# A change to a kernel

A Trainium2 kernel in raw Bass. Each change is traced through the code before it is run; then its result is given, and at the end why.

## The inputs

From the reference program:

~~~python
kernel_name = 'mk_prb_d1_jaxref_r8_047af4'
~~~

The reference program's inputs, by name, type and shape:

~~~text
L0_attn_x: float32 [2, 1024, 128]
L0_attn_qkv_w: float32 [384, 128]
L0_attn_qkv_b: float32 [384]
L0_attn_out_w: float32 [128, 128]
L0_attn_out_b: float32 [128]
L0_ffn_ew: float32 [6, 3]
L0_ffn_act_w: float32 [6]
L0_ffn_We: float32 [20, 128, 128]
L0_ffn_be: float32 [20, 128]
L0_ffn_Wq: float32 [6, 128, 128]
L0_ffn_Wk: float32 [6, 128, 128]
L0_ffn_Wv: float32 [6, 128, 128]
L0_ffn_Wo: float32 [6, 128, 128]
L0_ffn_ln_g: float32 [128]
L0_ffn_ln_b: float32 [128]
~~~

## The kernel

This version passes the check below. Parts that the changes do not touch are left out, as marked.

~~~python
import concourse.bass as bass
from concourse import mybir
from contextlib import ExitStack
F32 = mybir.dt.float32
BF16 = mybir.dt.bfloat16
ACT = mybir.ActivationFunctionType
ALU = mybir.AluOpType
AX = mybir.AxisListType
D = 128
NB, S = 2, 1024
T = NB * S
TT = T // 128
TB = S // 128
CH = 512
NCH = S // CH
HA, DA = 16, 8
HB, DB = 8, 16
NODES, PREV = 6, 5
UP = 8
RING = 4
STAGES = 4
KROW = 96
MROW = KROW
KALL = KROW + 3
STRIP = 32
GQ = 256
VW = 32
# ... lines 28 to 31 left out
Q_ROWS = [(0, 3, 1), (3, 6, 2), (4, 5, 1)]
K_ROWS = [(2, 5, 1), (1, 6, 4), (0, 1, 1)]
# ... lines 34 to 67 left out
NODE_AT = {(4, 4): ("node", 0), (4, 6): ("node", 1)}
PREP_AT = {(1, 1): ("k", 0), (1, 5): ("k", 1), (5, 1): ("q", 0), (5, 5): ("q", 1),
           (6, 1): ("v", 0), (6, 5): ("v", 1)}
PREP_A_AT = {(2, 2): ("k", 0), (3, 2): ("k", 1), (4, 2): ("q", 0), (5, 2): ("q", 1),
# ... lines 72 to 79 stand in the diff
TIMES = {"A0": 1, "AL": NB * HA // UP - 2, "AZ": 1, "B0": 1, "BL": (NODES - 1) * NB, "BE": 1, "T": 1}
EXTRA = {"A0": START_AT, "AL": {}, "AZ": PREP_A_AT, "B0": PREP_AT, "BL": {**NODE_AT, **PREP_AT},
         "BE": {**XA_AT, **FIN_AT}, "T": {}}
PREPARES = ("AZ", "B0", "BL")
CUT_AT = {**{k: {} for k in ("A0", "AL", "BE", "T")}, "AZ": {3: [0], 4: [1], 5: [2], 6: [3]},
# ... lines 85 to 124 left out
N_CONST = 12 + 2 * RING
# ... lines 126 to 130 left out
    which = kind_at(kind, k, 2)
# ... lines 132 to 134 left out
def dual_attention_kernel(nc, x, w_qk, w_va, w_oa, b_a, out_b, cos, sin, ew, act_w, we_t, we_q,
                          be, wq, wk, wv, wo, ln_g, ln_b, out):
    ctx = ExitStack()
    with ctx:
# ... lines 139 to 144 left out
        qk_dram = {"A": nc.dram_tensor("dram_qk_a", (2, 6, NB * HA * DA, S), BF16).ap(),
                   "B": nc.dram_tensor("dram_qk_b", (2, 6, NB * HB * DB, S), BF16).ap()}
        raw_dram = {"A": nc.dram_tensor("dram_raw_a", (NB * HA, 128, GQ), F32).ap(),
                    "B": nc.dram_tensor("dram_raw_b", (NB * HB, 128, GQ), F32).ap()}
        rec_dram = {"A": nc.dram_tensor("dram_rec_a", (NB, HA, S), F32).ap(),
                    "B": nc.dram_tensor("dram_rec_b", (NB, HB, S), F32).ap()}
        srcT = sb("srcT", [128, NODES * T])
        xtok = sb("xtok", [128, TT * D])
        qs = [sb(f"qs{s}", [128, S], BF16) for s in range(RING)]
        ks = [sb(f"ks{s}", [128, S], BF16) for s in range(RING)]
        vs = [sb(f"vs{s}", [128, TB, VW]) for s in range(RING)]
# ... lines 156 to 169 left out
        full = [sb(f"full{s}", [128, CH]) for s in range(STAGES)]
        parts = [sb(f"parts{s}", [128, 3, CH], BF16) for s in range(STAGES)]
# ... lines 172 to 178 left out
        ident = sb("ident", [128, 128])
        ident_h = sb("ident_h", [128, 128], BF16)
        pick_sum = sb("pick_sum", [128, 128])
        mask_q = sb("mask_q", [128, S])
        mask_k = sb("mask_k", [128, 128], BF16)
        ones_row = sb("ones_row", [1, 128])
        ewb = sb("ewb", [128, NODES * 3])
        actb = sb("actb", [128, NODES])
        be_sb = sb("be_sb", [128, NODES * 3])
# ... lines 188 to 193 left out
        mv = sb("mv", [128, TT * 2])
        rstd = sb("rstd", [128, TT])
        power = sb("power", [128, TT])
        zeros = sb("zeros", [128, CH])
        fin = sb("fin", [128, T])
        raw_w = srcT[:, 2 * T:5 * T]
        we_t_sb = raw_w[:, 0:NODES * 3 * D]
        we_q_sb = raw_w[:, NODES * 3 * D:NODES * 4 * D]
        w4_sb = raw_w[:, NODES * 4 * D:NODES * 8 * D]
        xn = fin
        exps = {"B": probs, "A": probs + [rec_b]}
        s1 = [pb(f"s1_{n}", [128, S]) for n in range(2)]
# ... lines 206 to 218 stand in the diff
         parts_done, v_ready, node_ready, vsrc_in, sums_in, ctx_in, rec_ready, rec_out, rec_in, ctx_ready, spread_ps, last_norm, last_in, last_ctx, xa_ps,
         xa_done, fin_ps, fin_sb, fin_stats, fin_pow, out_ready, stored) = [sem(n) for n in sems.split()]
        x_in = [sem(f"x_in{n}") for n in range(NB)]
        qk_in = [sem(f"qk_in{n}") for n in range(RING)]
        mrow_in = [sem(f"mrow_in{n}") for n in range(RING)]
# ... lines 224 to 229 stand in the diff
            if isinstance(value, int) and value <= 0:
                return
            eng.wait_ge(s, value)
        def walk(phase):
            phase("A0", 0, 0, 0)
# ... lines 235 to 251 left out
        def _(sp):
            xt = x.rearrange("(t p) d -> p t d", p=128)
            def load_x(h):
                sp.dma_start(xtok[:, h * S:(h + 1) * S].rearrange("p (t d) -> p t d", d=D),
                             xt[:, h * TB:(h + 1) * TB, :]).then_inc(x_in[h], 16)
# ... lines 257 to 260 left out
            sp.dma_start(table[:, 0:S], cos).then_inc(wa_in, 16)
            sp.dma_start(table[:, S:2 * S], sin).then_inc(wa_in, 16)
            sp.dma_start(w_a[:, 4 * D:5 * D], w_va).then_inc(wa_in, 16)
            sp.dma_start(w_a[:, 5 * D:6 * D], w_oa).then_inc(wa_in, 16)
            sp.dma_start(row_o[:, :], out_b).then_inc(wa_in, 16)
            sp.dma_start(ewb[:, :], ew.partition_broadcast(128)).then_inc(wb_in, 16)
            sp.dma_start(actb[:, :], act_w.partition_broadcast(128)).then_inc(wb_in, 16)
            sp.dma_start(be_sb[:, :], be).then_inc(wb_in, 16)
            sp.dma_start(we_t_sb, we_t).then_inc(wb_in, 16)
            sp.dma_start(we_q_sb.rearrange("p (n d) -> p n d", n=NODES),
                         we_q.rearrange("n p d -> p n d")).then_inc(wb_in, 16)
            for n, w in enumerate((wq, wk, wv, wo)):
                sp.dma_start(w4_sb[:, n * NODES * D:(n + 1) * NODES * D].rearrange("p (n d) -> p n d", n=NODES),
                             w.rearrange("n p d -> p n d")).then_inc(wb_in, 16)
            sp.dma_start(lng[:, :], ln_g.partition_broadcast(128)).then_inc(wb_in, 16)
            sp.dma_start(lnb[:, :], ln_b.partition_broadcast(128)).then_inc(wb_in, 16)
            def write_parts(which, n, rows, op, w, done, parts_ready, only=(0, 1, 2)):
                for part in only:
                    lo, hi, step = (Q_ROWS, K_ROWS)[op][part]
                    groups = len(range(lo, hi, step))
                    sp.wait_ge(*parts_ready[part])
                    sp.dma_start(qk_dram[which][op, lo:hi:step, rows, w * CH:(w + 1) * CH
                                                ].rearrange("r p s -> p r s"),
                                 parts[n % STAGES][:, part:part + 1, :].broadcast_to([128, groups, CH])
                                 ).then_inc(done, 16)
            def write_a(n, only=(0, 1, 2)):
# ... lines 287 to 298 stand in the diff
                which = "B" if kind[0] == "B" or (kind, k) == ("AZ", UP) else "A"
                row = 0 if (kind, k) == ("AZ", UP) else head_row(kind, r, k, b)
                dims, slot = (DA, DB)[which == "B"], k % RING
                if k < UP:
                    need(sp, pv_done, added(kind, r, k - RING))
                else:
                    need(sp, written, 4 * 3 * 16 * PREPS.after(kind, r))
                for op, dst in ((0, qs[slot]), (1, ks[slot])):
# ... lines 307 to 315 stand in the diff
                sp.dma_start(out.rearrange("(t p) d -> p t d", p=128)[:, t0:t0 + tiles, :],
                             fin[:, t0 * D:(t0 + tiles) * D].rearrange("p (t d) -> p t d", d=D)).then_inc(stored, 16)
            def norm_batches(kind, b):
                return {"B0": [0, 1], "BL": [b], "BE": [0], "T": [1]}.get(kind, [])
            def normed(kind):
                which, heads, width = ("A", HA, DA) if kind == "B0" else ("B", HB, DB)
                return which, heads, heads - (kind == "T"), width
            def read_before(kind, r, b, which_of, what):
                which, heads, some, width = normed(kind)
                cols = heads * S // 128
                for n in which_of:
                    batch = norm_batches(kind, b)[n]
# ... lines 328 to 411 left out
            for n in range(2):
                sp.wait_ge(ctx_out[n], 16 * (UP // 2 * (NB * HA // UP + NODES * NB) - n))
            sp.wait_ge(written, 4 * 3 * 16 * NODES * NB)
            sp.wait_ge(rec_out, 16 * NORMS.after("T", 0))
        @block.gpsimd
        def _(pool):
            pl = nc.gpsimd
            pl.memset(ident[:, :], 0.0).then_inc(pool_const, 1)
            pl.memset(mask_q[:, :], 0.0).then_inc(pool_const, 1)
            pl.memset(mask_k[:, :], 0.0).then_inc(pool_const, 1)
            pool.wait_ge(pool_const, 3)
            pl.affine_select(out=ident[:, :], in_=ident[:, :], pattern=[[-1, 128]], compare_op=ALU.not_equal,
                             fill=1.0, base=0, channel_multiplier=1).then_inc(pool_const, 1)
# ... lines 425 to 430 stand in the diff
                                 power[:, n * TB:(n + 1) * TB], ALU.pow).then_inc(ln_pow, 1)
            pl.affine_select(out=mask_q[:, S - 128:S], in_=mask_q[:, S - 128:S], pattern=[[-1, 128]],
# ... lines 433 to 440 stand in the diff
                             compare_op=ALU.not_equal, fill=1.0, base=-LROW, channel_multiplier=1
                             ).then_inc(pool_const, 1)
# ... lines 443 to 451 stand in the diff
                pl.tensor_tensor(parts[n % STAGES][:, 2, :], full[n % STAGES][:, :], parts[n % STAGES][:, 1, :],
                                 ALU.subtract).then_inc(a_low, 1)
            def deviations(n):
                t0, tiles = FINISH[n]
                pool.wait_ge(fin_stats, n + 1)
                pl.tensor_tensor(rstd[:, t0:t0 + tiles], rstd[:, t0:t0 + tiles], power[:, t0:t0 + tiles], ALU.pow
                                 ).then_inc(fin_pow, 1)
            def rest(n):
                pool.wait_ge(rope_hi, n + 1)
                pl.tensor_tensor(full[n % STAGES][:, :], full[n % STAGES][:, :], parts[n % STAGES][:, 0, :],
                                 ALU.subtract).then_inc(rope_res, 1)
            rest(0)
# ... lines 464 to 471 stand in the diff
                    u = UP * ph + k
                    if kind_at(kind, k, 1):
                        v, nm, mp = u - 1, neg_max[(k - 1) % 2], mparts[(k - 1) % 2]
                        pool.wait_ge(max_done, MAXIMA.before(kind, r) + (steps_before(kind, k, 0) if k else 0))
                        need(pool, mt_ready, v - 1)
                        pl.tensor_tensor(mp[:, 0:TB], nm[:, :], zeros[:, 0:TB], ALU.add).then_inc(max_parts, 1)
                        pool.wait_ge(max_parts, 4 * v + 1)
                        pl.tensor_tensor(mres[:, :], nm[:, :], mp[:, 0:TB], ALU.subtract).then_inc(max_parts, 1)
                        pool.wait_ge(max_parts, 4 * v + 2)
                        pl.tensor_tensor(mp[:, TB:2 * TB], mres[:, :], zeros[:, 0:TB], ALU.add).then_inc(max_parts, 1)
                        pool.wait_ge(max_parts, 4 * v + 3)
                        pl.tensor_tensor(mp[:, 2 * TB:3 * TB], mres[:, :], mp[:, TB:2 * TB],
                                         ALU.subtract).then_inc(max_parts, 1)
                    if kind != "T":
                        which = kind[0]
                        dims = (DA, DB)[which == "B"]
                        batch = {"A0": 0, "AL": r, "AZ": 1, "B0": 0, "BL": b * -1 + 1, "BE": 1}[kind]
                        head = {"AL": (r * -1 + 1) * UP, "AZ": UP}.get(kind, 0) + k
                        need(pool, pv_done, added(kind, r, k - RING))
                        if kind in ("A0", "AL") and k == 0:
                            pool.wait_ge(va_sb, TT // 4 if kind == "AL" else TB // 4)
                        if which == "B":
                            pool.wait_ge(v_ready, NCH * PREPS.before(kind, r))
                        src = (vtok_a, vtok_b)[which == "B"][:, :].rearrange("p (t d) -> p t d", d=D)
# ... lines 496 to 502 stand in the diff
                                         ).then_inc(x_ready, 1)
                    if kind == "A0" and 2 <= k < 2 + 2 * NCH:
                        n = 2 * NCH + k - 2
                        rest(n)
                        low_part(n)
                    if kind == "A0" and k == UP - 1:
                        pool.wait_ge(comp_sb, 3 * NODES)
                        pool.wait_ge(bias_used, 2)
                        pl.tensor_copy(cur[:, 0:2 * D], comp[:, 0:2 * D]).then_inc(cur_ready, 1)
                        pl.tensor_copy(cur_bias[:, 0:2], bias_b[:, 0:2]).then_inc(cur_ready, 1)
                    if kind == "BL" and k == 0:
# ... lines 514 to 518 left out
                        pl.tensor_copy(cur_bias[:, 0:2], bias_b[:, bass.ds(c * 3, 2)]).then_inc(cur_ready, 1)
                        pl.tensor_copy(cur_bias[:, 2:3], bias_b[:, bass.ds(c * 3 - 1, 1)]).then_inc(cur_ready, 1)
# ... lines 521 to 531 left out
                    for n in CUT_AT[kind].get(k, []):
# ... lines 533 to 535 left out
                        pl.tensor_tensor(p[:, 0, :], f[:, :], zeros[:, :], ALU.add).then_inc(parts_done, 1)
                        pool.wait_ge(parts_done, 4 * g + 1)
                        pl.tensor_tensor(f[:, :], f[:, :], p[:, 0, :], ALU.subtract).then_inc(parts_done, 1)
                        pool.wait_ge(parts_done, 4 * g + 2)
                        pl.tensor_tensor(p[:, 1, :], f[:, :], zeros[:, :], ALU.add).then_inc(parts_done, 1)
                        pool.wait_ge(parts_done, 4 * g + 3)
                        pl.tensor_tensor(p[:, 2, :], f[:, :], p[:, 1, :], ALU.subtract).then_inc(parts_done, 1)
# ... lines 543 to 546 left out
        def _(act):
            def transposed(g):
                act.wait_ge(xt_ps, g + 1)
                nc.scalar.copy(srcT[:, g * CH:(g + 1) * CH], half[g]).then_inc(xt_sb, 1)
            def high_part(n):
                act.wait_ge(rope_full, n + 1)
                need(act, a_written[n % STAGES], 3 * 16 * (n // STAGES))
                nc.scalar.copy(parts[n % STAGES][:, 0, :], full[n % STAGES][:, :]).then_inc(rope_hi, 1)
            def middle_part(n):
                act.wait_ge(rope_res, n + 1)
                nc.scalar.copy(parts[n % STAGES][:, 1, :], full[n % STAGES][:, :]).then_inc(rope_mid, 1)
            def values_a(g):
                act.wait_ge(va_ps, g + 1)
                nc.scalar.copy(vtok_a[:, g * CH:(g + 1) * CH], half[2 + g]).then_inc(va_sb, 1)
            def products(n):
# ... lines 562 to 583 stand in the diff
                for k in range(STEPS[kind]):
                    u = UP * ph + k
                    for i in range(TURNS[kind]):
                        if i == MT_SLOT[which_turns(kind)] + 1 and kind_at(kind, k, 1):
                            act.wait_ge(mt_ready, u)
                            need(act, mrow_in[(k - 3) % RING], 16 * (2 * ph + (k - 3) // RING + 1)
                                 if kind_at(kind, k, 3) else 0)
                            nc.scalar.copy(mrows[(k - 1) % 2][:, :], misc_rows).then_inc(mrow_sb, 1)
                        which = kind_at(kind, k, 2)
                        j = step_at(kind, which, i)
                        if j is not None:
# ... lines 595 to 598 left out
                            for n, (lo, hi) in enumerate(pieces(which, j)):
                                bank = (piece_no(kind, k, j) + n) % 2
# ... lines 601 to 603 left out
                        if i == 0 and kind_at(kind, k, 3):
                            act.wait_ge(pv_done, added(kind, r, k - 3))
                            need(act, ctx_out[(k - 3) % 2], 16 * ((UP // 2) * ph + (k - 3) // 2))
                            nc.scalar.copy(csb[(k - 3) % 2][:, :], cps[:, 0:GQ]).then_inc(ctx_sb, 1)
                        if kind == "A0" and 2 <= k < 2 + 2 * NCH and i == 1:
                            high_part(2 * NCH + k - 2)
                        if kind == "A0" and 2 <= k < 2 + 2 * NCH and i == 3:
                            middle_part(2 * NCH + k - 2)
                        done = (k, i - 1) if i else (k - 1, TURNS[kind] - 1)
# ... lines 613 to 619 stand in the diff
                    act.wait_ge(fin_ps, w + 1)
                    nc.scalar.copy(fin[:, w * CH:(w + 1) * CH], misc[:, :]).then_inc(fin_sb, 1)
            walk(phase)
            for w in range(NCH):
                act.wait_ge(fin_ps, NCH + w + 1)
                nc.scalar.copy(fin[:, S + w * CH:S + (w + 1) * CH], (misc, s2[0])[w][:, :]).then_inc(fin_sb, 1)
        @block.vector
        def _(dve):
            ve = nc.vector
            order = [0]
            def after(ins):
                order[0] += 1
                ins.then_inc(dve_order, 1)
                dve.wait_ge(dve_order, order[0])
            def moments(src, t0, tiles):
                for t in range(t0, t0 + tiles):
                    last = ve.bn_stats(stats[:, 6 * t:6 * t + 6], src[:, t * D:(t + 1) * D])
                after(last)
                for t in range(t0, t0 + tiles):
# ... lines 639 to 654 stand in the diff
                n, h = m // 2, m % 2
                w, op = n // 2 % NCH, n % 2
                dve.wait_ge(rot_ps, m + 1)
                need(dve, rope_full, n)
                ve.scalar_tensor_tensor(rope[h][:, :], bank[:, :], bias_a[:, 2 * op + h:2 * op + h + 1],
                                        table[:, h * S + w * CH:h * S + (w + 1) * CH], ALU.add, ALU.mult
                                        ).then_inc(rot_done, 1)
                if h:
                    dve.wait_ge(rot_done, m + 1)
                    need(dve, a_low, n - STAGES + 1)
                    ve.tensor_tensor(full[n % STAGES][:, :], rope[0][:, :], rope[1][:, :], ALU.add
                                     ).then_inc(rope_full, 1)
            dve.wait_ge(wa_in, 16 * 6)
            for n in range(2 * NCH):
                for h in range(2):
# ... lines 670 to 677 stand in the diff
                ve.tensor_scalar(comp[:, (5 * n + 3) * D:(5 * n + 4) * D], w4_sb[:, (3 * NODES + n) * D:(3 * NODES + n + 1) * D],
                                 actb[:, n:n + 1], None, ALU.mult)
                last = ve.tensor_scalar(comp[:, (5 * n + 4) * D:(5 * n + 5) * D], we_q_sb[:, n * D:(n + 1) * D],
                                        ewb[:, 3 * n:3 * n + 1], None, ALU.mult)
            last.then_inc(wo_ready, 1)
            def biases(w):
                dve.wait_ge(bias_ps, w + 1)
                if w == 0:
                    ve.tensor_tensor(vbias[:, :], misc[:, 0:3 * NODES], ewb[:, :], ALU.mult).then_inc(bias_used, 1)
                    dve.wait_ge(bias_used, 1)
                    after(ve.tensor_copy(bias_b[:, :], vbias[:, :]))
                    after(ve.tensor_tensor(bias_b[:, 2:3 * NODES:3], be_sb[:, 0:3 * NODES:3], ewb[:, 0:3 * NODES:3],
                                           ALU.mult))
                elif w == 1:
                    ve.tensor_tensor(bias_b[:, 2:3 * NODES:3], misc[:, 0:NODES], bias_b[:, 2:3 * NODES:3],
                                     ALU.add).then_inc(bias_used, 1)
                elif w == 2:
                    ve.tensor_tensor(row_o[:, :], misc[0:1, 0:128], row_o[:, :], ALU.add)
# ... lines 696 to 702 stand in the diff
                moments(fin, t0, tiles)
                ve.tensor_scalar_add(rstd[:, t0:t0 + tiles], mv[:, 2 * t0 + 1:2 * (t0 + tiles):2], EPS_B
                                     ).then_inc(fin_stats, 1)
            def finish(n):
                t0, tiles = FINISH[n]
                dve.wait_ge(fin_pow, n + 1)
                for t in range(t0, t0 + tiles):
                    last = ve.tensor_scalar(fin[:, t * D:(t + 1) * D], fin[:, t * D:(t + 1) * D], mv[:, 2 * t:2 * t + 1],
# ... lines 711 to 715 left out
                ve.tensor_tensor(fin[:, cols], fin[:, cols], xtok[:, cols], ALU.add).then_inc(out_ready, 1)
            def take_projection(kind, r, c, b, ph, what, w):
                dve.wait_ge(prep_ps, PREP_STEPS.before(kind, r) + prep_no(kind, what, w))
                if what == "v":
                    need(dve, vs_ready, UP * ph)
                    ve.tensor_copy(vtok_b[:, bass.ds(b * TB * D + w * CH, CH)], misc[:, :]).then_inc(v_ready, 1)
# ... lines 722 to 731 left out
            def phase(kind, r, c, b):
# ... lines 733 to 736 left out
                for k in range(STEPS[kind]):
                    u = UP * ph + k
                    for i in range(TURNS[kind]):
                        if kind != "T":
# ... lines 741 to 744 left out
                            for t, lo, hi in query_tiles(kind[0], i):
                                scores, peak = s1[n % 2][:, lo:hi], neg_max[k % 2][:, t:t + 1]
                                if kind[0] == "A":
                                    last = ve.tensor_tensor_reduce(
                                        out=scores, in0=scores, in1=mask_q[:, S - hi + lo:S], scale=-1.0,
                                        scalar=-MASKED, op0=ALU.add, op1=ALU.min, accum_out=peak)
                                else:
                                    last = ve.tensor_reduce(peak, scores, AX.X, ALU.max, negate=True)
                            last.then_inc(max_done, 1)
                        if NORMS.per[kind] and (k, i) == ((2, 7) if kind in ("BL", "BE", "T") else (SPREAD_AT[kind], 0)):
                            dve.wait_ge(sums_in, 16 * NORMS.after(kind, r))
                            cols = (HA if kind == "B0" else HB) * S // 128
                            rows = 128 - (kind == "T") * S // cols
                            for n in range(NORMS.per[kind]):
# ... lines 759 to 766 stand in the diff
                            take_projection(kind, r, c, b, ph, what, g)
                        if what == "xa":
                            dve.wait_ge(x_ready, 1)
                            dve.wait_ge(xa_ps, g + 1)
                            ve.tensor_tensor(xtok[:, g * CH:(g + 1) * CH], misc[:, :], xtok[:, g * CH:(g + 1) * CH],
# ... lines 772 to 775 left out
            ve.tensor_tensor(csb[1][:, :], csb[1][:, :], vsrc[:, 0:GQ], ALU.mult).then_inc(last_norm, 1)
# ... lines 777 to 788 left out
        def _(pe):
            te = nc.tensor
            def mm(dst, lhsT, rhs, start=True, stop=True):
                return te.matmul(dst, lhsT, rhs, start=start, stop=stop)
            def mm_strips(dst, lhsT, rhs, start=True, stop=True):
                for c0 in range(0, 128, STRIP):
                    last = te.matmul(dst[c0:c0 + STRIP, :], lhsT[:, c0:c0 + STRIP], rhs, start=start, stop=stop,
# ... lines 796 to 808 stand in the diff
            def values_a(g, bank):
                for t in range(4):
                    last = mm(bank[:, t * D:(t + 1) * D], srcT[:, (4 * g + t) * D:(4 * g + t + 1) * D],
# ... lines 812 to 831 stand in the diff
                if m == 7:
# ... lines 833 to 848 stand in the diff
                        last = mm(misc[:, n:n + 1], comp[:, (5 * n + 3) * D:(5 * n + 4) * D],
                                  vbias[:, 3 * n + 2:3 * n + 3])
                elif w == 2:
                    mm(misc[0:1, 0:128], bias_a[:, 4:5], w_a[:, 5 * D:6 * D])
                    last = mm(misc[0:1, 128:256], bias_b[:, 3 * NODES - 1:3 * NODES], ident[:, :])
                else:
# ... lines 855 to 864 stand in the diff
                if i == 0:
                    need(pe, ctx_sb, u)
                    pe.wait_ge(vs_ready, u + 1)
                for j, at, q0 in key_tiles(which, i):
                    blocks = exps[which][i % N_PROBS[which]].rearrange("p (t n) -> p t n", n=128)
                    for g in range(S // GQ):
# ... lines 871 to 873 left out
                        first, step = at // 128 + mine[0] - q0 // 128, mine[-1] - mine[0] or 1
                        last = te.matmul(cps[g * VW:(g + 1) * VW, GQ - 128 * len(mine):GQ], vs[k % RING][:, j, :],
# ... lines 876 to 878 left out
                last.then_inc(pv_done, 1)
            def release(kind, r, what, w):
                preps = PREPS.before(kind, r)
                if what == "mt":
                    return mrow_sb, UP * PHASES.before(kind, r) + w
                if what == "node":
                    return node_ready, 2 * NODE_PHASES.before(kind, r) + w + 1
                if what in ("q", "k"):
# ... lines 887 to 894 stand in the diff
                uses = sorted(uses + [(*at, 1, *v) for at, v in EXTRA[kind].items()])
                n = [x[:3] for x in uses].index((k, i, int(extra)))
                if n:
                    need(pe, *release(kind, r, *uses[n - 1][3:]))
                else:
                    need(pe, mrow_sb, UP * PHASES.before(kind, r) - 1)
            def extra(kind, r, c, b, what, w):
# ... lines 902 to 908 left out
                elif what in ("q", "k"):
# ... lines 910 to 914 left out
                    mm_strips(misc[:, :], cur[:, op * D:(op + 1) * D], srcT[:, bass.ds(at, CH)]).then_inc(prep_ps, 1)
                elif what == "v":
                    pe.wait_ge(vsrc_in, 16 * PREPS.after(kind, r))
                    for t in range(4):
                        last = mm_strips(misc[:, t * D:(t + 1) * D], vsrc[:, w * CH + t * 128:w * CH + (t + 1) * 128],
                                  comp[:, bass.ds(c * 5 * D + 2 * D, D)])
# ... lines 921 to 926 stand in the diff
                elif what == "va":
                    values_a(w, misc)
                elif what == "xa":
                    pe.wait_ge(ctx_ready, NB)
                    for t in range(4):
                        at = 4 * w // TB * S + block_column("A", (4 * w + t) % TB)
                        last = mm_strips(misc[:, t * D:(t + 1) * D], ctx_a[:, at:at + 128], w_a[:, 5 * D:6 * D])
                    last.then_inc(xa_ps, 1)
# ... lines 935 to 937 left out
            def last_node(batch, w, bank, terms):
                at = (5 * (NODES - 1)) * D
                for t in range(4 * w, 4 * w + 4):
# ... lines 941 to 946 left out
                    if "context" in terms:
                        last = mm_strips(dst, ctx_b[:, tok], comp[:, at + 3 * D:at + 4 * D], start=False,
                                  stop="skip" in terms or t % 4 == 3)
                if "context" in terms:
                    last.then_inc(fin_ps, 1)
            def score_piece(kind, r, k, j, n):
                which = kind_at(kind, k, 2)
                q, ky = qs[(k - 2) % RING], ks[(k - 2) % RING]
                lo, hi = pieces(which, j)[n]
                x0 = piece_no(kind, k, j) + n
                bank = s2[x0 % 2]
                need(pe, exp_done, PIECES.before(kind, r) + x0 - 1)
                for t, at, q0 in key_tiles(which, j):
# ... lines 960 to 963 left out
                    last = mm_strips(bank[:, first - lo:end - lo], ky[0:KALL, t * 128:(t + 1) * 128],
                                     q[0:KALL, q0 + first - at:q0 + end - at], stop=not diagonal)
                    if diagonal:
                        last = mm_strips(bank[:, at - lo:at - lo + 128], ident_h[:, :], mask_k[:, :],
                                         start=False)
                last.then_inc(s2_ready, 1)
            def phase(kind, r, c, b):
                ph = PHASES.before(kind, r)
                for k in range(STEPS[kind]):
                    u = UP * ph + k
                    which = kind_at(kind, k, 2)
                    for i in range(TURNS[kind]):
                        j = step_at(kind, which, i)
                        rest = []
                        if j is not None:
                            if i == 0:
                                pe.wait_ge(mrow_in[(k - 2) % RING], 16 * (2 * ph + (k - 2) // RING + 1))
                            score_piece(kind, r, k, j, 0)
                            rest = range(1, len(pieces(which, j)))
                        if kind != "T":
# ... lines 984 to 989 stand in the diff
                                for lo, hi in pieces(kind[0], i):
                                    lo, hi = max(lo, at), min(hi, end)
                                    if lo >= hi:
                                        continue
                                    last = mm_strips(s1[n % 2][:, lo:hi], q[0:KROW, t * 128:(t + 1) * 128],
                                              ky[0:KROW, lo - at:hi - at])
                            last.then_inc(s1_ready, 1)
# ... lines 997 to 1003 left out
                        if i == MT_SLOT[which_turns(kind)] and kind_at(kind, k, 1):
                            pe.wait_ge(max_parts, 4 * u)
                            bank_free(kind, r, k, i, False)
                            te.transpose(misc_rows, mparts[(k - 1) % 2][:, :], ident_h[:, :]).then_inc(mt_ready, 1)
# ... lines 1008 to 1012 left out
            mm_strips(s1[0][:, 0:GQ], pick_sum[:, :], csb[1][:, :]).then_inc(spread_ps, 1)
            pe.wait_ge(fin_sb, NCH)
# ... lines 1015 to 1020 left out
def rotation_tables():
    import numpy as np
    half = DA // 2
# ... lines 1024 to 1029 left out
def kernel(**inputs):
# ... lines 1031 to 1035 left out
    w, bias = a["attn_qkv_w"], a["attn_qkv_b"]
# ... lines 1037 to 1062 left out
~~~

## The check

Each version is built for the chip and then run in the instruction-level simulator with its race detector on. The run must end, and the outputs must be finite and agree with the reference within bounds. A version can fail by a data race, a semaphore race, a deadlock, NaN or inf, wrong values, a read of memory that it has not written, or a refusal by the build. The simulator fills memory that was never written with NaN and refuses most reads of bytes that still belong to an earlier tile.

## Change 1, to the kernel above

~~~diff
--- before.py
+++ after.py
@@ -72,8 +72,8 @@
              (6, 2): ("v", 0), (6, 4): ("v", 1)}
 XA_AT = {(1, 1): ("xa", 0), (1, 5): ("xa", 1), (2, 1): ("xa", 2), (2, 5): ("xa", 3)}
 FIN_AT = {(4, 4): ("fin", 0), (4, 6): ("fin", 1)}
-START_AT = {(0, 0): ("bias", 1), (0, 1): ("bias", 2), (0, 2): ("bias", 3),
-            (0, 4): ("rot", 8), (1, 2): ("rot", 9), (1, 4): ("rot", 10), (2, 2): ("rot", 11),
+START_AT = {(0, 0): ("b0", 0), (0, 1): ("b0", 1), (0, 2): ("b0", 2), (0, 3): ("tr", 2),
+            (0, 4): ("rot", 8), (1, 0): ("tr", 3), (1, 1): ("prod", 5), (1, 3): ("bias", 1), (2, 0): ("bias", 2), (2, 3): ("bias", 3), (1, 2): ("rot", 9), (1, 4): ("rot", 10), (2, 2): ("rot", 11),
             (2, 4): ("rot", 12), (3, 2): ("rot", 13), (3, 4): ("rot", 14), (4, 2): ("rot", 15),
             (4, 4): ("va", 2), (5, 2): ("va", 3)}
 KINDS = ["A0", "AL", "AZ", "B0", "BL", "BE", "T"]
@@ -206,13 +206,13 @@
         s2 = [pb(f"s2_{n}", [128, CH]) for n in range(2)]
         cps = pb("cps", [128, CH])
         misc = pb("misc", [128, CH])
-        sems = ("wqk_in wa_in wb_in dve_const pool_const ln_stats ln_pow xn_ready xt_ps xt_sb dve_order rot_ps rot_done "
+        sems = ("wqk_in wa_in wb_in dve_const pool_const ln_stats ln_pow first_in xn_ready xn_late xt_ps xt_sb dve_order rot_ps rot_done "
                 "rope_full rope_hi rope_res rope_mid a_low va_ps va_sb comp_ps comp_sb wo_ready bias_ps bias_used x_ready "
                 "cur_ready s1_ready max_done max_parts "
                 "mt_ready mrow_sb s2_ready exp_done pv_done ctx_sb vs_ready prep_ps prep_full parts_done v_ready "
                 "node_ready vsrc_in sums_in ctx_in rec_ready rec_out rec_in ctx_ready spread_ps last_norm last_in last_ctx xa_ps xa_done fin_ps fin_sb "
                 "fin_stats fin_pow out_ready stored")
-        (wqk_in, wa_in, wb_in, dve_const, pool_const, ln_stats, ln_pow, xn_ready, xt_ps, xt_sb, dve_order, rot_ps, rot_done,
+        (wqk_in, wa_in, wb_in, dve_const, pool_const, ln_stats, ln_pow, first_in, xn_ready, xn_late, xt_ps, xt_sb, dve_order, rot_ps, rot_done,
          rope_full, rope_hi, rope_res, rope_mid, a_low, va_ps, va_sb, comp_ps, comp_sb, wo_ready, bias_ps,
          bias_used, x_ready, cur_ready, s1_ready, max_done,
          max_parts, mt_ready, mrow_sb, s2_ready, exp_done, pv_done, ctx_sb, vs_ready, prep_ps, prep_full,
@@ -224,6 +224,7 @@
         ctx_out = [sem(f"ctx_out{n}") for n in range(2)]
         written = sem("written")
         a_written = [sem(f"a_written{n}") for n in range(STAGES)]
+        product_bank = [s1[0], s1[0][:, CH:S], s2[0], s2[1], cps, misc]
         half = [s1[n // 2][:, n % 2 * CH:(n % 2 + 1) * CH] for n in range(4)]
         misc_rows = misc[0:3 * TB, 0:64].bitcast(BF16)
         def need(eng, s, value):
@@ -287,12 +288,31 @@
                 b, w, op = n // (2 * NCH), n // 2 % NCH, n % 2
                 write_parts("A", n, slice(b * 128, (b + 1) * 128), op, w, a_written[n % STAGES],
                             [(rope_hi, n + 1), (rope_mid, n + 1), (a_low, n + 1)], only)
-            for n in range(2 * NCH):
+            def first_head(n, part):
+                w, op = n // 2, n % 2
+                lo, hi, step = (Q_ROWS, K_ROWS)[op][part]
+                sp.wait_ge((rope_hi, rope_mid, a_low)[part], n + 1)
+                for r in range(lo, hi, step):
+                    sp.dma_start((qs, ks)[op][0][r * DA:(r + 1) * DA, w * CH:(w + 1) * CH], parts[n][0:DA, part, :]
+                                 ).then_inc(first_in, 16)
+            for n in range(NCH):
                 write_a(n, [0])
                 if n:
                     write_a(n - 1, [2])
                 write_a(n, [1])
-            write_a(2 * NCH - 1, [2])
+            sp.wait_ge(dve_const, 3 * RING)
+            first_head(2, 0)
+            write_a(1, [2])
+            first_head(2, 1)
+            first_head(3, 0)
+            first_head(2, 2)
+            for n in range(NCH):
+                sp.wait_ge(a_written[n], 3 * 16)
+                sp.dma_start((qs, ks)[n][0][0:6 * DA, 0:CH], qk_dram["A"][n, :, 0:DA, 0:CH]).then_inc(qk_in[0], 16)
+            first_head(3, 1)
+            first_head(3, 2)
+            for n in (2, 3):
+                write_a(n)
             for s in a_written:
                 sp.wait_ge(s, 3 * 16)
             def load_unit(kind, r, k, b):
@@ -307,9 +327,7 @@
                     sp.dma_start(dst[0:6 * dims, :],
                                  qk_dram[which][op, :, bass.ds(row * dims, dims), :]
                                  ).then_inc(qk_in[slot], 16)
-            sp.wait_ge(dve_const, 3 * RING)
             sp.wait_ge(pool_const, N_CONST)
-            load_unit("A0", 0, 0, 0)
             def store(n):
                 t0, tiles = FINISH[n]
                 sp.wait_ge(out_ready, n + 1)
@@ -425,6 +443,12 @@
             pl.memset(power[:, :], -0.5).then_inc(pool_const, 1)
             pool.wait_ge(pool_const, 5)
             pl.tensor_copy(ident_h[:, :], ident[:, :]).then_inc(pool_const, 1)
+            for s in range(RING):
+                pool.wait_ge(pool_const, 6 + s)
+                pl.memset(ks[s][MROW:128, :], 1.0).then_inc(pool_const, 1)
+            pool.wait_ge(pool_const, 6 + RING)
+            pl.memset(ones_row[:, :], 1.0).then_inc(pool_const, 1)
+            pl.memset(zeros[:, :], 0.0).then_inc(pool_const, 1)
             for n in range(NB):
                 pool.wait_ge(ln_stats, n + 1)
                 pl.tensor_tensor(rstd[:, n * TB:(n + 1) * TB], rstd[:, n * TB:(n + 1) * TB],
@@ -433,8 +457,6 @@
                              compare_op=ALU.is_ge, fill=MASKED, base=0, channel_multiplier=1).then_inc(pool_const, 1)
             pl.affine_select(out=mask_k[:, :], in_=mask_k[:, :], pattern=[[1, 128]], compare_op=ALU.is_ge,
                              fill=MASKED, base=0, channel_multiplier=-1).then_inc(pool_const, 1)
-            pl.memset(ones_row[:, :], 1.0).then_inc(pool_const, 1)
-            pl.memset(zeros[:, :], 0.0).then_inc(pool_const, 1)
             pl.memset(pick_sum[:, :], 0.0).then_inc(pool_const, 1)
             pool.wait_ge(pool_const, 11)
             pl.affine_select(out=pick_sum[:, :], in_=pick_sum[:, :], pattern=[[-VW, 128 // VW], [0, VW]],
@@ -443,9 +465,6 @@
             pool.wait_ge(dve_const, 3 * RING)
             for s in range(RING):
                 pl.memset(vs[s][:, :, LROW:LROW + 1], 1.0).then_inc(pool_const, 1)
-            for s in range(RING):
-                pool.wait_ge(pool_const, N_CONST - RING + s)
-                pl.memset(ks[s][MROW:128, :], 1.0).then_inc(pool_const, 1)
             pool.wait_ge(pool_const, N_CONST)
             def low_part(n):
                 pool.wait_ge(rope_mid, n + 1)
@@ -464,8 +483,11 @@
             for n in range(1, 2 * NCH):
                 if n < 2 * NCH - 1:
                     rest(n)
-                low_part(n - 1)
-            low_part(2 * NCH - 1)
+                if n < 2 * NCH - 1:
+                    low_part(n - 1)
+            for t in range(TB, TT):
+                pl.tensor_scalar(xn[:, t * D:(t + 1) * D], xtok[:, t * D:(t + 1) * D], mv[:, 2 * t:2 * t + 1],
+                                 rstd[:, t:t + 1], ALU.subtract, ALU.mult).then_inc(xn_late, 1)
             def phase(kind, r, c, b):
                 ph = PHASES.before(kind, r)
                 for k in range(STEPS[kind]):
@@ -496,7 +518,7 @@
                         pl.tensor_copy(vs[k % RING][:, :, 0:dims],
                                        src[:, bass.ds(batch * TB, TB), bass.ds(head * dims, dims)]
                                        ).then_inc(vs_ready, 1)
-                    if kind == "A0" and k == 0:
+                    if kind == "A0" and k == 6:
                         pool.wait_ge(bias_used, 4)
                         xt3 = xtok[:, :].rearrange("p (t d) -> p t d", d=D)
                         pl.tensor_tensor(xt3, xt3, lnb[:, :].unsqueeze(1).broadcast_to([128, TT, D]), ALU.add
@@ -562,22 +584,21 @@
                 for w in range(3):
                     act.wait_ge(comp_ps, n + 1)
                     nc.scalar.activation(comp[:, (5 * n + w) * D:(5 * n + w + 1) * D],
-                                         half[n % 4][:, w * D:(w + 1) * D], ACT.Copy,
+                                         product_bank[n][:, w * D:(w + 1) * D], ACT.Copy,
                                          scale=ewb[:, 3 * n + w:3 * n + w + 1]).then_inc(comp_sb, 1)
             transposed(0)
             transposed(1)
             for n in range(2 * NCH):
                 high_part(n)
-                if n == 0:
-                    transposed(2)
-                    transposed(3)
+                if n == 2:
+                    act.wait_ge(wb_in, 16 * 11)
+                    products(0)
+                if n == 3:
+                    values_a(0)
                 middle_part(n)
-            act.wait_ge(wb_in, 16 * 11)
-            products(0)
             products(1)
-            for g in range(TB // 4):
-                values_a(g)
-            for n in range(2, NODES):
+            values_a(1)
+            for n in range(2, NODES - 1):
                 products(n)
             def phase(kind, r, c, b):
                 ph = PHASES.before(kind, r)
@@ -613,7 +634,12 @@
                         if done in EXTRA[kind]:
                             extra(kind, r, c, b, ph, *EXTRA[kind][done])
             def extra(kind, r, c, b, ph, what, w):
-                if what == "va":
+                if what == "tr":
+                    act.wait_ge(xt_ps, w + 1)
+                    nc.scalar.copy(srcT[:, w * CH:(w + 1) * CH], misc[:, :]).then_inc(xt_sb, 1)
+                elif what == "prod":
+                    products(w)
+                elif what == "va":
                     act.wait_ge(va_ps, w + 1)
                     nc.scalar.copy(vtok_a[:, w * CH:(w + 1) * CH], misc[:, :]).then_inc(va_sb, 1)
                 elif what == "fin":
@@ -639,16 +665,15 @@
                     last = ve.bn_aggr(mv[:, 2 * t:2 * t + 2], stats[:, 6 * t:6 * t + 6])
                 after(last)
             for s in range(RING):
-                for ring in (qs[s][:, :], ks[s][:, :], vs[s][:, :, :]):
+                for ring in (qs[s][:, :], ks[s][0:MROW, :], vs[s][:, :, :]):
                     ve.memset(ring, 0.0).then_inc(dve_const, 1)
             for n in range(NB):
                 dve.wait_ge(x_in[n], 16)
                 moments(xtok, n * TB, TB)
                 ve.tensor_scalar_add(rstd[:, n * TB:(n + 1) * TB], mv[:, 2 * n * TB + 1:2 * (n + 1) * TB:2], EPS_A
                                      ).then_inc(ln_stats, 1)
-            for t in range(TT):
-                if t % TB == 0:
-                    dve.wait_ge(ln_pow, t // TB + 1)
+            dve.wait_ge(ln_pow, 1)
+            for t in range(TB):
                 ve.tensor_scalar(xn[:, t * D:(t + 1) * D], xtok[:, t * D:(t + 1) * D], mv[:, 2 * t:2 * t + 1],
                                  rstd[:, t:t + 1], ALU.subtract, ALU.mult).then_inc(xn_ready, 1)
             def turn(m, bank):
@@ -670,8 +695,14 @@
                     turn(2 * n + h, (s2[0], s2[1], cps, misc)[(2 * n + h) % 4])
             n = 2 * NCH - 1
             dve.wait_ge(rope_hi, n + 1)
+            dve.wait_ge(rope_res, n)
             ve.tensor_tensor(full[n % STAGES][:, :], full[n % STAGES][:, :], parts[n % STAGES][:, 0, :],
                              ALU.subtract).then_inc(rope_res, 1)
+            for n in (2 * NCH - 2, 2 * NCH - 1):
+                dve.wait_ge(rope_mid, n + 1)
+                dve.wait_ge(a_low, n)
+                ve.tensor_tensor(parts[n % STAGES][:, 2, :], full[n % STAGES][:, :], parts[n % STAGES][:, 1, :],
+                                 ALU.subtract).then_inc(a_low, 1)
             dve.wait_ge(pool_const, N_CONST)
             dve.wait_ge(wb_in, 16 * 11)
             for n in range(NODES):
@@ -696,7 +727,6 @@
                     ve.tensor_copy(row_n[:, :], misc[0:1, 128:256]).then_inc(bias_used, 1)
                 else:
                     ve.tensor_tensor(lnb[:, :], misc[:, 0:128], lnb[:, :], ALU.add).then_inc(bias_used, 1)
-            biases(0)
             def last_moments(n):
                 t0, tiles = FINISH[n]
                 dve.wait_ge(fin_sb, (t0 + tiles) // 4)
@@ -759,8 +789,8 @@
                                 ve.reciprocal(sums[0:rows, n * cols:(n + 1) * cols],
                                               sums[0:rows, n * cols:(n + 1) * cols]).then_inc(rec_ready, 1)
                         what, g = EXTRA[kind].get((k, i), ("", 0))
-                        if what == "bias":
-                            biases(g)
+                        if what == "bias" or (what, g) == ("b0", 2):
+                            biases(g * (what == "bias"))
                         if what == "rot":
                             turn(g, misc)
                         if what in ("node", "q", "k", "v"):
@@ -796,13 +826,14 @@
                                      tile_position=(0, c0))
                 return last
             pe.wait_ge(pool_const, 4)
-            def transposes(batch):
-                for t in range(batch * TB, (batch + 1) * TB):
-                    pe.wait_ge(xn_ready, t + 1)
-                    last = te.transpose(half[t // 4][:, t % 4 * 128:(t % 4 + 1) * 128], xn[:, t * D:(t + 1) * D],
-                                        ident[:, :])
-                    if t % 4 == 3:
-                        last.then_inc(xt_ps, 1)
+            def transposes(g, bank):
+                for t in range(4 * g, 4 * g + 4):
+                    if t < TB:
+                        pe.wait_ge(xn_ready, t + 1)
+                    else:
+                        pe.wait_ge(xn_late, t - TB + 1)
+                    last = te.transpose(bank[:, t % 4 * 128:(t % 4 + 1) * 128], xn[:, t * D:(t + 1) * D], ident[:, :])
+                last.then_inc(xt_ps, 1)
             def rotate(m, bank):
                 chunk, w = m // 4, m % 4
                 mm(bank[:, :], w_a[:, w * D:(w + 1) * D], srcT[:, chunk * CH:(chunk + 1) * CH]).then_inc(rot_ps, 1)
@@ -812,20 +843,17 @@
                               w_a[:, 4 * D:5 * D])
                 last.then_inc(va_ps, 1)
             def products(n):
-                need(pe, va_sb, min(n - 1, 2))
-                need(pe, comp_sb, 3 * (n - 3))
                 for w in range(3):
-                    last = mm(half[n % 4][:, w * D:(w + 1) * D], we_t_sb[:, (3 * n + w) * D:(3 * n + w + 1) * D],
+                    last = mm(product_bank[n][:, w * D:(w + 1) * D], we_t_sb[:, (3 * n + w) * D:(3 * n + w + 1) * D],
                               w4_sb[:, (w * NODES + n) * D:(w * NODES + n + 1) * D])
                 last.then_inc(comp_ps, 1)
-            transposes(0)
+            for g in range(2):
+                transposes(g, half[g])
             pe.wait_ge(wqk_in, 16)
             for m in range(4 * NCH):
                 pe.wait_ge(xt_sb, m // 4 + 1)
                 need(pe, rot_done, m - 3)
                 rotate(m, (s2[0], s2[1], cps, misc)[m % 4])
-                if m == 3:
-                    transposes(1)
                 if m == 5:
                     pe.wait_ge(wb_in, 16 * 11)
                     products(0)
@@ -833,16 +861,20 @@
                     products(1)
             pe.wait_ge(wa_in, 16 * 6)
             for g in range(TB // 4):
-                pe.wait_ge(xt_sb, 3 + g)
                 values_a(g, half[2 + g])
+            for n in range(2, 5):
+                pe.wait_ge(rot_done, n + 3)
+                products(n)
+            def edge_biases(w):
+                for n in range(2 * w, 2 * w + 2):
+                    for x in range(3):
+                        last = mm(misc[:, 3 * n + x:3 * n + x + 1],
+                                  w4_sb[:, (x * NODES + n) * D:(x * NODES + n + 1) * D],
+                                  be_sb[:, 3 * n + x:3 * n + x + 1])
+                if w == 2:
+                    last.then_inc(bias_ps, 1)
             def biases(w):
-                if w == 0:
-                    for n in range(NODES):
-                        for x in range(3):
-                            last = mm(misc[:, 3 * n + x:3 * n + x + 1],
-                                      w4_sb[:, (x * NODES + n) * D:(x * NODES + n + 1) * D],
-                                      be_sb[:, 3 * n + x:3 * n + x + 1])
-                elif w == 1:
+                if w == 1:
                     pe.wait_ge(bias_used, 1)
                     pe.wait_ge(wo_ready, 1)
                     for n in range(NODES):
@@ -855,10 +887,8 @@
                     last = mm(misc[:, 0:128], ones_row[:, :], row_o[:, :])
                 last.then_inc(bias_ps, 1)
             pe.wait_ge(rot_done, 4 * NCH)
-            biases(0)
-            for n in range(2, NODES):
-                products(n)
-            pe.wait_ge(comp_sb, 3 * NODES)
+            pe.wait_ge(comp_sb, 3 * 2)
+            pe.wait_ge(va_sb, TB // 4)
             pe.wait_ge(pool_const, N_CONST)
             def context(which, u, i, k, exp_no):
                 pe.wait_ge(exp_done, exp_no)
@@ -887,8 +917,12 @@
                     return prep_full, 4 * preps + 2 * (what == "q") + w + 1
                 if what == "v":
                     return v_ready, NCH * preps + w + 1
-                if what in ("bias", "rot", "va"):
-                    return {"bias": bias_used, "rot": rot_done, "va": va_sb}[what], w + 1
+                if what in ("bias", "rot", "va", "tr"):
+                    return {"bias": bias_used, "rot": rot_done, "va": va_sb, "tr": xt_sb}[what], w + 1
+                if what == "b0":
+                    return bias_used, w // 2
+                if what == "prod":
+                    return comp_sb, 3 * (w + 1)
                 return (xa_done, w + 1) if what == "xa" else (fin_sb, w + 1)
             def bank_free(kind, r, k, i, extra):
                 uses = [(u, MT_SLOT[which_turns(kind)], 0, "mt", u) for u in range(STEPS[kind]) if kind_at(kind, u, 1)]
@@ -921,6 +955,12 @@
                     last.then_inc(prep_ps, 1)
                 elif what == "bias":
                     biases(w)
+                elif what == "b0":
+                    edge_biases(w)
+                elif what == "tr":
+                    transposes(w, misc)
+                elif what == "prod":
+                    products(w)
                 elif what == "rot":
                     pe.wait_ge(xt_sb, w // 4 + 1)
                     rotate(w, misc)
@@ -984,6 +1024,8 @@
                             q, ky = qs[k % RING], ks[k % RING]
                             if i == 0:
                                 pe.wait_ge(qk_in[k % RING], 32 * (2 * ph + k // RING + 1))
+                                if (kind, k) == ("A0", 0):
+                                    pe.wait_ge(first_in, 16 * 12)
                             n = steps_before(kind, k, 0) + i
                             need(pe, max_done, MAXIMA.before(kind, r) + n - 1)
                             for t, at, end in query_tiles(kind[0], i):
~~~

### Trace

1. The diff, in order.
   - START_AT: new misc turns b0, tr and prod; the bias turns move.
   - Semaphores first_in and xn_late, and a list product_bank, are added.
   - SP: first_head fills qs[0]/ks[0] from parts; the other half comes from qk_dram into qk_in[0]; `load_unit("A0", 0, 0, 0)` and one dve_const wait move or go.
   - Pool constants: ks row memsets, ones_row and zeros move earlier on pool_const; pick_sum stays after the mask selects.
   - Pool: two low parts go, and xn for tiles 8–15 comes in; the x_ready add moves to k = 6.
   - ACT: the copies are reordered, with new extras tr and prod.
   - DVE: ks memset shortened to rows 0:96, half of xn, low parts 2 and 3, and biases(0) becomes a turn.
   - PE: transposes per bank, products into new banks, edge_biases, new releases, a wait on first_in.

2. First unit's loads. Q_ROWS give 3+2+1 = 6 rows and K_ROWS 3+2+1 = 6, so first_head(2, ·) and first_head(3, ·) issue 12 DMAs, each +16. PE waits `first_in, 16 * 12`, the full sum. For n = 2, op = 0 and w = 1: columns 512:1024 of qs[0]; n = 3 does the same for ks[0]. The loop over n = 0, 1 fills columns 0:512 after `sp.wait_ge(a_written[n], 3 * 16)`, and adds 32 to qk_in[0], matching PE's first wait of 32. SP waits `dve_const, 3 * RING` before the first write, so the DVE zeroing lands first. Pool's ks write covers rows 96:128 only, and the DMAs rows 0:48. Closed by these disjoint ranges.

3. Rope parts. Does rope_res or a_low get increments from two engines out of order? Pool runs rest(0), rest(1), low 0, rest(2), low 1. DVE waits `rope_res, n` = 3 before its own fourth increment. For n = 2 it waits a_low >= 2, then for n = 3 a_low >= 3. Each handover is ordered. full[2] reaches DVE through rope_mid >= 3, which ACT gives only after rope_res >= 3. Closed.

4. Product banks. products(0) and products(1) go to the two banks of s1[0] after xt_sb >= 2 (needed from m = 4), so ACT has finished reading them. products(2), (3), (4) wait rot_done 5, 6, 7: the last rotations in s2[0], s2[1] and cps are m = 4, 5, 6, whose turns give exactly those values. values_a takes s1[1], untouched until then. Before A0, `pe.wait_ge(comp_sb, 3 * 2)` and `va_sb, TB // 4` release s1. Scores reach s2 only at k = 2; the misc use after prod 5 at (1, 1) waits comp_sb 18 through release, which covers s2 and cps too. No bank conflict shows.

5. misc turns. b0 writes 18 columns over (0,0) to (0,2); release for w = 0 and 1 gives `w // 2` = 0, so no wait, and DVE reads only after bias_ps at w = 2. tr 2 at (0,3) then needs bias_used 1. rot 8 waits xt_sb >= 3, given by ACT one turn after tr 2. bias 1, 2 and 3 fall at (1,3), (2,0), (2,3), and Pool's wait for bias_used 4 sits at k = 6. No cycle appears in the printed lines; the PE lines that place extras within a turn are partly left out.

6. xn on Pool. rstd for batch 1 is written by Pool's pow with ln_pow, and DVE no longer waits for ln_pow 2. Is Pool's own read ordered? Between them Pool executes `pool.wait_ge(pool_const, N_CONST)`, whose later increments come from Pool instructions issued after the pow. Each core finishes its share in turn, so full completion of the later ones covers the pow. PE reads xn through xn_late. Closed.

7. pool_const counts. Old order: ident, mask_q, mask_k memsets 1–3; ident select 4; power 5; ident_h 6; mask_q select 7; mask_k select 8; ones_row 9; zeros 10; pick_sum memset 11. Then `pool.wait_ge(pool_const, 11)` stood for that memset. New order: 1–6 unchanged; four ks memsets 7–10; ones_row 11; zeros 12; mask_q select 13; mask_k select 14; pick_sum memset 15; pick_sum select 16; four vs memsets 17–20. The total is 20 = 12 + 2 * RING, so the final wait still agrees.

8. The wait of 11 was not changed. Does it still order the memset before the select? The lines stand in sequence: `pl.memset(pick_sum[:, :], 0.0).then_inc(pool_const, 1)`, `pool.wait_ge(pool_const, 11)`, `pl.affine_select(out=pick_sum[:, :], in_=pick_sum[:, :], ...`. The value 11 is reached by ones_row, four increments earlier. The wait therefore passes while the pick_sum memset may be in flight. The select reads and overwrites all of pick_sum, and no other wait stands between them.

9. Is engine order enough here? The Trainium skill's GPSIMD Engine Reference states that completion gates only what waits on the semaphore and does not hold back the next Pool instruction; its stale-read case is for partitions of different cores, while here each core rereads its own partitions, so silicon may well give the right numbers. The check, though, runs a race detector over ordering. The kernel puts a wait between dependent Pool instructions elsewhere even with identical partitions: max_parts 4v+1 to 4v+3, parts_done 4g+1 to 4g+3, and pool_const 5 before ident_h. A detector that follows semaphores sees a write and a read-write of pick_sum unordered.

10. Weighing. The loads, banks, counts and handovers all close. The stale threshold is certain on every schedule, and stands early, in Pool's constant setup, ahead of any later trouble. The values would probably be right, so the expected first failure is a reported data race on pick_sum; the residual doubt is whether the detector orders back-to-back Pool instructions by itself.

Verdict before the run: it fails with a data race (chance of passing: 17 in 100).

### Result

The version failed with a data race.

~~~text
RaceCondition: Single-core race (core 0)
READ(pick_sum) without proper synchronization with prior op WRITE(pick_sum) which is Pool instruction #22, but this READ is only synchronized with Pool instructions through #16.
Prior Instruction I-1572 :  PL Memset out=[dt.float32@pick_sum_set:[[128, 128], [1, 128]]] mode=Const constant=0  update:S[pool_const]++1
Current Instruction I-1574 :  PL TensorScalarAffineSelect out=[dt.float32@pick_sum_set:[[128, 128], [1, 128]]] in=[R[Pool_val_1065353216_1575], dt.float32@pick_sum_set:[[128, 128], [1, 128]]] base=-16 pattern=[[-32, 4], [0, 32]] channel_multiplier=1 compare_op=AluOpType.not_equal fill_value=nan  update:S[pool_const]++1
~~~

## Why change 1 failed

Another version passed the same check. Against the failing version:

~~~diff
--- before.py
+++ after.py
@@ -458,7 +458,7 @@
             pl.affine_select(out=mask_k[:, :], in_=mask_k[:, :], pattern=[[1, 128]], compare_op=ALU.is_ge,
                              fill=MASKED, base=0, channel_multiplier=-1).then_inc(pool_const, 1)
             pl.memset(pick_sum[:, :], 0.0).then_inc(pool_const, 1)
-            pool.wait_ge(pool_const, 11)
+            pool.wait_ge(pool_const, N_CONST - RING - 1)
             pl.affine_select(out=pick_sum[:, :], in_=pick_sum[:, :], pattern=[[-VW, 128 // VW], [0, VW]],
                              compare_op=ALU.not_equal, fill=1.0, base=-LROW, channel_multiplier=1
                              ).then_inc(pool_const, 1)
~~~

The rule comes from the message: a Pool read must be synchronised with the earlier Pool write. `pool.wait_ge(pool_const, 11)` guarded `pl.memset(pick_sum[:, :], 0.0)` while that memset gave increment 11: three memsets, the ident select, power, ident_h, two mask selects, ones_row, zeros, pick_sum. The change moved the four ks memsets, ones_row and zeros ahead of the two mask selects. Now the ks memsets give 7–10, ones_row 11, zeros 12, the mask selects 13 and 14, the pick_sum memset 15. The wait, left at 11, ends with ones_row, so the select reads pick_sum with no wait on its memset. The message agrees: the memset is Pool #22, while the select is synchronised only through #16; ones_row is six Pool instructions before it, with zeros, two pows and two selects between.

The repair waits for `N_CONST - RING - 1` = 20 - 4 - 1 = 15, the memset's own increment, so it restores the order and cures it.

Harm on a chip is unclear and not run. Both operands start at partition 0 over 128 partitions, so each core rereads its own 16. The GPSIMD Engine Reference describes stale reads for partitions another core wrote, and does not settle this same-core case.

The trace in hindsight. The forecast was right. Steps 7 and 8 decided it: the recount put the pick_sum memset at 15 and ones_row at 11, with no wait between them that covers the memset, as the message shows. Step 10's doubt, whether the detector orders neighbouring Pool instructions by itself, is settled for this pair: it does not. Step 6, on the pow before xn, rested on an argument about cores finishing in turn; the passing version keeps those lines, so the checker accepts them, which settles nothing about a chip. Step 5 left the order of extras within a turn partly to lines left out.

To carry over. When a change moves increments of a shared counting semaphore across a wait with a fixed number, recount which instruction reaches that number, even if the final total is unchanged.
